# A change to a kernel

A Trainium2 kernel in Tile. Each change is traced through the code before it is run; then its result is given, and at the end why.

## The inputs

From the reference program:

~~~python
kernel_name = 'mk_adj_resnorm_d2_adj_512_afa544'
def setup_inputs(seed: int = 0):
    np.random.seed(seed)
    _w = jnp.asarray
    def _rec_inputs():
        import jax
        import jax.numpy as jnp
        _gk = jax.random.key(seed)
        x = -0.0002928 + 1 * jax.random.normal(jax.random.fold_in(_gk, 1), (64, 256, 512), jnp.float32)
        _a = jax.random.bernoulli(jax.random.fold_in(_gk, 2), 0.125, (256, 256))
        _af = _a.astype(jnp.float32)
        adj = _af
        return x, adj
    x, adj = _rec_inputs()
    def _L0_gnn_setup():
        import jax, jax.numpy as jnp
        import numpy as np
        B, N, D, H = (4, 2048, 512, 8)
        HD = D // H
        key = jax.random.key(seed)
        ks = jax.random.split(key, 10)
        x = jax.random.normal(ks[0], (B, N, D), dtype=jnp.float32)
        adj = (jax.random.uniform(ks[1], (N, N)) < 0.1).astype(jnp.float32)
        s = 1.0 / np.sqrt(D)
        Wq = jax.random.normal(ks[2], (D, D), dtype=jnp.float32) * s
        Wk = jax.random.normal(ks[3], (D, D), dtype=jnp.float32) * s
        Wv = jax.random.normal(ks[4], (D, D), dtype=jnp.float32) * s
        Wo = jax.random.normal(ks[5], (D, D), dtype=jnp.float32) * s
        bq = jnp.zeros((D,), jnp.float32)
        bk = jnp.zeros((D,), jnp.float32)
        bv = jnp.zeros((D,), jnp.float32)
        bo = jnp.zeros((D,), jnp.float32)
        return {'x': x, 'adj': adj, 'Wq': Wq, 'bq': bq, 'Wk': Wk, 'bk': bk, 'Wv': Wv, 'bv': bv, 'Wo': Wo, 'bo': bo}
    _L0_gnn_all = _L0_gnn_setup()
    _L0_gnn_in = {k: v for k, v in _L0_gnn_all.items() if k in ('Wq', 'bq', 'Wk', 'bk', 'Wv', 'bv', 'Wo', 'bo', )}
    del _L0_gnn_all
    def _L1_gnn_setup():
        import jax, jax.numpy as jnp
        import numpy as np
        B, N, D, O = (8, 4096, 512, 512)
        key = jax.random.key(seed)
        k1, k2, k3, k4 = jax.random.split(key, 4)
        x = jax.random.normal(k1, (B, N, D), dtype=jnp.float32)
        adj = jax.random.uniform(k2, (N, N), dtype=jnp.float32)
        weight = jax.random.normal(k3, (D, O), dtype=jnp.float32) * 0.02
        bias = jax.random.normal(k4, (O,), dtype=jnp.float32) * 0.02
        return {'x': x, 'adj': adj, 'weight': weight, 'bias': bias}
    _L1_gnn_all = _L1_gnn_setup()
    _L1_gnn_in = {k: v for k, v in _L1_gnn_all.items() if k in ('weight', 'bias', )}
    del _L1_gnn_all
    return {
        "x": x,
        "adj": adj,
        "L0_gnn_Wq": _L0_gnn_in["Wq"],
        "L0_gnn_bq": _L0_gnn_in["bq"],
        "L0_gnn_Wk": _L0_gnn_in["Wk"],
        "L0_gnn_bk": _L0_gnn_in["bk"],
        "L0_gnn_Wv": _L0_gnn_in["Wv"],
        "L0_gnn_bv": _L0_gnn_in["bv"],
        "L0_gnn_Wo": _L0_gnn_in["Wo"],
        "L0_gnn_bo": _L0_gnn_in["bo"],
        "L1_gnn_weight": _L1_gnn_in["weight"],
        "L1_gnn_bias": _L1_gnn_in["bias"],
    }
~~~

## The kernel

This version passes the check below.

~~~python
import math
from contextlib import ExitStack
import concourse.bass as bass
import concourse.tile as tile
from concourse import mybir
from concourse.masks import make_identity
F32 = mybir.dt.float32
F32R = mybir.dt.float32r
I32 = mybir.dt.int32
AF = mybir.ActivationFunctionType
OP = mybir.AluOpType
AX = mybir.AxisListType
P = 128
H = 8
EPS = 1e-5
FINE = 4096.0
MASKED = -1000000000.0
RANGE = 1e15
def tile_adj_resnorm(tc, x, adj, wq, bq, wk, bk, wv, bv, wo, bo, w1, b1, out):
    good = fast(tc, x, adj, wq, bq, wk, bk, wv, bv, wo, bo, w1, b1, out)
    with tc.If(good < P):
        general(tc, x, adj, wq, bq, wk, bk, wv, bv, wo, bo, w1, b1, out)
def fast(tc, x, adj, wq, bq, wk, bk, wv, bv, wo, bo, w1, b1, out):
    nc = tc.nc
    B, N, D = x.shape
    HD = D // H
    DC = D // P
    NC = N // P
    NP = B // 2
    HF = D // 2
    assert B % 2 == 0 and B > 2 and D == 512 and N == 256 and HD == 64
    qscale = 1.0 / math.sqrt(HD)
    xc = x.rearrange("(t b) (c p) d -> t b c p d", b=2, p=P)
    xb = x.rearrange("(t b) (m i) (d q j) -> t d q i (b m) j", b=2, i=32, d=DC, q=4)
    xr = x.rearrange("(t b) (c p) d -> t p b c d", b=2, p=P)
    outr = out.rearrange("(t b) (c p) d -> t b p c d", b=2, p=P)
    ctx = ExitStack()
    pool = lambda name, bufs, **kw: ctx.enter_context(tc.tile_pool(name=name, bufs=bufs, **kw))
    cpool = pool("consts", 1)
    xpool = pool("xp", 1)
    stage = pool("stage", 4)
    parts = pool("parts", 4)
    chunks = pool("chunks", 3)
    differences = pool("differences", 4)
    wring = pool("wr", 6)
    scratch = pool("scratch", 1, space=bass.MemoryType.DRAM)
    rpool = pool("rp", 2)
    one = pool("one", 1)
    qk = pool("qk", 3)
    four = pool("four", 4)
    small = pool("small", 2)
    ps_at = pool("ps_at", 4, space=bass.MemoryType.PSUM)
    ps_mm = pool("ps_mm", 4, space=bass.MemoryType.PSUM)
    XC, R, XF, XG, XL, XD, Q, K, V, E, SM, O, HL, Y, ST, CP, CUT = ({} for _ in range(17))
    def load_x(p, i):
        if p < NP:
            t = XC[p, i] = stage.tile([P, D], F32, name="x")
            for q in range(4):
                nc.sync.dma_start(t[q * 32:(q + 1) * 32].rearrange("i (m j) -> i m j", j=32), xb[p, i, q])
    def load_r(p):
        if p < NP:
            t = rpool.tile([P, 2, NC, D], F32, name="r")
            nc.sync.dma_start(t, xr[p])
            R[p] = [t[:, b] for b in range(2)]
    ones = cpool.tile([P, 32], F32, name="ones")
    nc.gpsimd.memset(ones, 1.0)
    for i in range(4):
        t = XC[0, i] = four.tile([P, D], F32, name="v")
        nc.sync.dma_start(t, xc[0, i // 2, i % 2])
    ident = one.tile([P, P], F32, name="zc")
    make_identity(nc, ident)
    def by_partition(b, name):
        t = cpool.tile([P, DC], F32, name=name)
        nc.sync.dma_start(t, b.rearrange("(c p) -> p c", p=P))
        return t
    def on_all(b, name):
        t = cpool.tile([P, D], F32, name=name)
        nc.sync.dma_start(t, b.partition_broadcast(P))
        return t
    SOURCE = dict(v=wv, q=wq, k=wk, o=wo, l=w1)
    WP, SCRATCH, RAW = {}, {}, {}
    STREAM = [(name, p, i) for w in range(1, NP - 1) for name, p in
              (("o", w - 1), ("v", w + 1), ("q", w + 1), ("k", w + 1),
               *([("l", w - 1)] if w < NP - 2 else [("o", w), ("l", w - 1)])) for i in range(3)]
    def load_w(n=1):
        for _ in range(n):
            if STREAM:
                name, p, i = STREAM.pop(0)
                t = wring.tile([P, DC, D], F32R, name="wr")
                nc.gpsimd.dma_start(t, SCRATCH[name, i])
                WP[name, p, i] = t
    def raw_weight(name, tiles, queue):
        for i in range(3):
            SCRATCH[name, i] = scratch.tile([P, DC, D], F32, name=f"{name}{i}")
        n = DC // len(tiles)
        for i, t in enumerate(tiles):
            for k in range(n):
                RAW[name, i * n + k] = t[:, k]
            w = SOURCE[name][i * n * P:(i + 1) * n * P]
            if name == "o":
                for a in range(n):
                    queue.dma_start(t[:, a], w.rearrange("(h a i) e -> a h i e", h=4, a=2)[a])
            else:
                queue.dma_start(t, w.rearrange("(c p) e -> p c e", p=P))
    def split_w(name, k):
        if name == "l":
            high, low = (chunks.tile([P, D], F32R, name=n) for n in ("chigh", "clow"))
            diff = differences.tile([P, D], F32R, name="cdiff")
        else:
            high, low, diff = (parts.tile([P, D], F32R, name=n) for n in ("high", "low", "diff"))
        cut = one.tile([P, D], F32, name="cut")
        cut_low(RAW[name, k], cut, low)
        difference(RAW[name, k], low, diff)
        nc.scalar.activation(high, cut, AF.Copy)
        nc.scalar.activation(low, low.bitcast(F32), AF.Copy, scale=FINE)
        nc.scalar.activation(diff, diff.bitcast(F32), AF.Copy, scale=-1 / FINE)
        for i, part in enumerate((high, low, diff)):
            nc.sync.dma_start(SCRATCH[name, i][:, k], part.bitcast(F32))
    LOADS = [(1 + n // 4, n % 4) for n in range(4 * NP - 4)]
    def load_next():
        if LOADS:
            load_x(*LOADS.pop(0))
    def cut_low(a, cut, low):
        nc.vector.tensor_scalar(cut.bitcast(I32), a.bitcast(I32), -int(FINE), None, op0=OP.bitwise_and)
        nc.vector.tensor_tensor(low, a, cut, op=OP.subtract)
    def difference(a, low, diff):
        nc.vector.scalar_tensor_tensor(diff, low.bitcast(F32), -(FINE + 1), a, op0=OP.mult, op1=OP.add)
    raw_weight("v", [four.tile([P, 2, D], F32, name="o") for _ in range(2)], nc.scalar)
    nc.scalar.activation(small.tile([P, 1], F32, name="table"), ones[:, 0:1], AF.Exp)
    whole = lambda: [rpool.tile([P, DC, D], F32, name="r")]
    raw_weight("q", whole(), nc.sync)
    bq_s, bk_s = by_partition(bq, "bq"), by_partition(bk, "bk")
    raw_weight("k", whole(), nc.sync)
    adj_s = one.tile([P, NC, N], F32, name="sm")
    nc.sync.dma_start(adj_s, adj.rearrange("(c p) m -> p c m", p=P))
    for _ in range(4):
        load_next()
    bv_s = cpool.tile([P, DC], F32, name="bv")
    for d in range(DC):
        nc.sync.dma_start(bv_s[:, d:d + 1], bv.rearrange("(g h a i u) -> g a h i u", h=4, a=2, i=32, u=1)[d // 2, d % 2])
    bo_s, b1_s = on_all(bo, "bo"), on_all(b1, "b1")
    power = cpool.tile([P, 4], F32, name="power")
    nc.gpsimd.memset(power, -0.5)
    adjT = cpool.tile([P, NC, N], F32R, name="adjT")
    mask = adjT.bitcast(F32)
    acc = cpool.tile([P, N // 32], F32, name="acc")
    def adj_t():
        pt = ps_mm.tile([P, NC, N], F32, name="mm")
        for mc in range(NC):
            for c in range(NC):
                nc.tensor.transpose(pt[:, mc, c * P:(c + 1) * P], adj_s[:, c, mc * P:(mc + 1) * P], ident)
        nc.vector.tensor_copy(adjT, pt)
        square = one.tile([P, NC, N], F32, name="vc")
        nc.vector.tensor_tensor(square, adj_s, adj_s, op=OP.mult)
        nc.vector.tensor_tensor(square, square, adj_s, op=OP.not_equal)
        nc.vector.memset(acc, 0.0)
        nc.vector.tensor_reduce(acc[:, 0:1], square, AX.XY, OP.max)
        nc.vector.tensor_scalar(acc, acc, RANGE * RANGE, None, op0=OP.mult)
    def bv_wo():
        wide = one.tile([P, DC, P], F32, name="vc")
        nc.vector.tensor_copy(wide, bv_s[:, :, None].to_broadcast([P, DC, P]))
        pm = ps_mm.tile([P, D], F32, name="mm")
        for d in range(DC):
            nc.tensor.matmul(pm, wide[:, d, :], RAW["o", d], start=d == 0, stop=d == DC - 1)
        nc.vector.tensor_tensor(bo_s, bo_s, pm, op=OP.add)
    due = []
    def later(n, f, *args):
        due.append([n, f, args])
    def tick():
        for d in due:
            d[0] -= 1
        ready = [d for d in due if d[0] <= 0]
        due[:] = [d for d in due if d[0] > 0]
        for _, f, args in ready:
            f(*args)
    BANKS = {}
    DEEP = [("l", NP - 3, 1), ("l", NP - 3, 3)] + [(n, p, j) for n in "ol" for p in (NP - 2, NP - 1) for j in (1, 3)]
    DEEP.remove(("o", NP - 2, 1))
    def x_t(p, i):
        xs = XC.pop((p, i))
        if p == 0:
            pt = ps_mm.tile([P, DC, P], F32, name="mm")
            if i == 0:
                for d in range(DC):
                    if d % 2 == 0:
                        t = qk.tile([P, 2, D], F32, name="kT")
                    XF[p, d] = t[:, d % 2]
            for d in range(DC):
                nc.tensor.transpose(pt[:, d, :], xs[:, d * P:(d + 1) * P], ident)
            for d in range(DC):
                to = XF[p, d][:, i * P:(i + 1) * P]
                if d % 2:
                    nc.scalar.activation(to, pt[:, d], AF.Copy)
                else:
                    nc.vector.tensor_copy(to, pt[:, d])
        else:
            if p > 1:
                XF[p, i] = xpool.tile([P, D], F32, name="xT")
                XC[p, i] = xs
            elif i % 2 == 0:
                t = four.tile([P, 2, D], F32, name="o")
                XF[p, i], XF[p, i + 1] = t[:, 0], t[:, 1]
            nc.vector.transpose(XF[p, i], xs)
            if p == 1:
                load_next()
    def x_parts(p, k):
        XG[p, k], XL[p, k] = (parts.tile([P, D], F32R, name=n) for n in ("high", "low"))
        cut_low(XF[p, k], XC[p, k], XL[p, k])
        later(1, x_high, p, k)
    def x_diff(p, k):
        XD[p, k] = parts.tile([P, D], F32R, name="diff")
        difference(XF.pop((p, k)), XL[p, k], XD[p, k])
    def x_high(p, k):
        nc.scalar.activation(XG[p, k], XC.pop((p, k)), AF.Copy)
        load_next()
    def chunk_parts(name, p, j):
        a = (O if name == "o" else Y)[p, j // 2][:, j % 2].rearrange("p k i -> p (k i)")
        cut = one.tile([P, D], F32, name="cut")
        if (name, p, j) in DEEP:
            high, low, diff = (parts.tile([P, D], F32R, name=n) for n in ("high", "low", "diff"))
        else:
            high, low = (chunks.tile([P, D], F32R, name=n) for n in ("chigh", "clow"))
            diff = differences.tile([P, D], F32R, name="cdiff")
        cut_low(a, cut, low)
        difference(a, low, diff)
        CP[name, p, j] = high, low, diff
        CUT[name, p, j] = cut
        later(1, chunk_high, name, p, j)
    def chunk_high(*chunk):
        if chunk in CUT:
            nc.scalar.activation(CP[chunk][0], CUT.pop(chunk), AF.Copy)
    def operands(name, p, j, i, k):
        if (name, p, i) in WP:
            w = WP[name, p, i][:, k]
            rows = CP[name, p, j][i][:, k * P:(k + 1) * P] if name in "ol" else (XG, XL, XD)[i][p, k]
        else:
            w, rows = RAW[name, k], XF[p, k]
        if name in "vqk":
            return (rows[:, j * P:(j + 1) * P], w) if name == "v" else (w[:, j * P:(j + 1) * P], rows)
        return rows, w
    def part_product(pm, name, p, j, i):
        begins = (name, p, 1) in WP
        for k in range(DC):
            nc.tensor.matmul(pm, *operands(name, p, j, i, k), start=k == 0 and i == begins, stop=k == DC - 1,
                             skip_group_check=True)
    def near(name, p, j):
        chunk_high(name, p, j)
        pm = BANKS[name, p, j] = ps_mm.tile([P, D], F32, name="mm")
        if (name, p, 1) in WP:
            part_product(pm, name, p, j, 1)
        part_product(pm, name, p, j, 0)
        if (name, p, 1) in WP:
            nc.scalar.activation(pm, pm, AF.Copy, scale=1 + 1 / FINE)
    def far(name, p, j):
        pm = BANKS.pop((name, p, j))
        if (name, p, 2) in WP:
            part_product(pm, name, p, j, 2)
        b, c = divmod(j, 2)
        if name in "ol":
            r = R[p][b][:, c]
            if p < NP - 2:
                if j == 0:
                    ST[p, name] = small.tile([P, 4], F32, name="sums")
                nc.vector.scalar_tensor_tensor(r, pm, 1.0, r, op0=OP.mult, op1=OP.add, accum_out=ST[p, name][:, j:j + 1])
                if j == 3:
                    norm(p, name)
            else:
                nc.vector.tensor_tensor(r, r, pm, op=OP.add)
                norm_tile(p, name, j)
        elif name == "v":
            if c == 0:
                V[p, b] = four.tile([P, NC, D], F32, name="v")
            nc.scalar.activation(V[p, b][:, c], pm, AF.Copy)
        else:
            T, bias = (K, bk_s) if name == "k" else (Q, bq_s)
            if c == 0:
                T[p, b] = qk.tile([P, 2, 2, N], F32, name=name + "T")
            nc.scalar.activation(T[p, b][:, c].rearrange("p b i -> p (b i)"), pm, AF.Identity, bias=bias[:, j:j + 1])
    UNITS = [(g, b) for g in range(2) for b in range(2)]
    def scores(p, u):
        g, b = UNITS[u]
        for kc in range(NC):
            sc = [ps_at.tile([P, 2, N], F32, name="at") for s in range(2)]
            for a in range(2):
                for s in range(2):
                    r = slice(s * HD, (s + 1) * HD)
                    nc.tensor.matmul(sc[s][:, a, :], K[p, g][r, a, b, kc * P:(kc + 1) * P], Q[p, g][r, a, b, :],
                                     start=True, stop=True)
            e = E[p, u, kc] = one.tile([P, 2, 2, N], F32, name=f"e{kc}")
            for s in range(2):
                nc.scalar.activation(e[:, s], sc[s], AF.Exp, scale=qscale)
            later(1 + kc, masked, p, u, kc)
    def masked(p, u, kc):
        e = E[p, u, kc].rearrange("p s a n -> p (s a) n")
        nc.vector.tensor_tensor(e, e, mask[:, kc:kc + 1, :].to_broadcast([P, 4, N]), op=OP.mult)
        if kc:
            later(1, summed, p, u)
    def summed(p, u):
        sm = SM[p, u] = one.tile([P, 2, 2, N], F32, name="sm")
        nc.vector.tensor_tensor(sm, E[p, u, 0], E[p, u, 1], op=OP.add)
    def values(p, u):
        g, b = UNITS[u]
        if g == 0:
            O[p, b] = four.tile([P, NC, DC, P], F32, name="o")
        while (p, u) not in SM:
            tick()
        e = [E.pop((p, u, kc)) for kc in range(NC)]
        sm = SM.pop((p, u))
        at = ps_at.tile([P, 2, N], F32, name="at")
        for h in range(4):
            nc.tensor.matmul(at[h * 32:(h + 1) * 32, 0, :], ones, sm[:, h % 2, h // 2, :], start=True, stop=True)
        zc = one.tile([P, N], F32, name="zc")
        nc.scalar.activation(zc, at[:, 0, :], AF.Copy)
        at = ps_at.tile([P, 2, N], F32, name="at")
        for a in range(2):
            for kc in range(NC):
                for h in range(4):
                    col = g * HF + h * HD + a * 32
                    nc.tensor.matmul(at[h * 32:(h + 1) * 32, a, :], V[p, b][:, kc, col:col + 32],
                                     e[kc][:, h % 2, h // 2, :], start=kc == 0, stop=kc == NC - 1)
        vc = one.tile([P, 2, N], F32, name="vc")
        nc.scalar.activation(vc, at, AF.Copy)
        divided(p, u, vc, zc)
    def divided(p, u, vc, zc):
        g, b = UNITS[u]
        z = one.tile([P, N], F32, name="z")
        nc.vector.transpose(z, zc)
        z1 = z.rearrange("p (j k) -> p j k", k=32)[:, :, 0]
        rz = small.tile([P, N // 32], F32, name="rz")
        nc.vector.reciprocal(rz, z1)
        rs = one.tile([P, N], F32, name="zc")
        nc.vector.transpose(rs, rz[:, :, None].to_broadcast([P, N // 32, 32]))
        nc.vector.tensor_tensor(O[p, b][:, :, 2 * g:2 * g + 2].rearrange("p c a i -> p a c i"),
                                vc.rearrange("p a (c i) -> p a c i", c=NC),
                                rs.rearrange("p (c i) -> p c i", c=NC)[:, None].to_broadcast([P, 2, NC, P]), op=OP.mult)
        seen = small.tile([P, N // 32], F32, name="seen")
        nc.gpsimd.tensor_tensor(seen, rz, z1, op=OP.add)
        nc.gpsimd.tensor_tensor(acc, acc, seen, op=OP.add)
    def biased(p, b, bias):
        nc.vector.tensor_tensor(R[p][b], R[p][b], bias[:, None, :].to_broadcast([P, NC, D]), op=OP.add)
    def with_bo(p, b):
        biased(p, b, bo_s)
    def norm(p, name):
        mean = small.tile([P, 4], F32, name="mean")
        nc.vector.tensor_scalar(mean, ST.pop((p, name)), -1 / D, None, op0=OP.mult)
        squares = small.tile([P, 4], F32, name="squares")
        for j in range(4):
            later(1 + j // 2, squared, p, j, mean, squares)
        later(2, inverse_roots, p, name, mean, squares)
    def squared(p, j, mean, squares):
        waste = one.tile([P, D], mybir.dt.bfloat16, name="z")
        nc.scalar.activation(waste, R[p][j // 2][:, j % 2], AF.Square, bias=mean[:, j:j + 1], accum_out=squares[:, j:j + 1])
    def inverse_roots(p, name, mean, squares):
        nc.vector.tensor_scalar(squares, squares, 1 / D, EPS, op0=OP.mult, op1=OP.add)
        rstd = small.tile([P, 4], F32, name="rstd")
        nc.gpsimd.tensor_tensor(rstd, squares, power, op=OP.pow)
        later(1, less_of, p, name, 0, mean, rstd)
    def norm_tile(p, name, j):
        st = small.tile([P, nc.vector.BN_STATS_DIM], F32, name="st")
        nc.vector.bn_stats(st, R[p][j // 2][:, j % 2])
        mv = small.tile([P, nc.vector.BN_AGGR_DIM], F32, name="mv")
        nc.vector.bn_aggr(mv, st)
        ve = small.tile([P, 1], F32, name="ve")
        nc.vector.tensor_scalar(ve, mv[:, 1:2], EPS, None, op0=OP.add)
        rstd = small.tile([P, 1], F32, name="rstd1")
        nc.gpsimd.tensor_tensor(rstd, ve, power[:, 0:1], op=OP.pow)
        mean = small.tile([P, 1], F32, name="mean1")
        nc.vector.tensor_scalar(mean, mv[:, 0:1], -1.0, None, op0=OP.mult)
        later(1, less_of, p, name, j, mean, rstd)
    def less_of(p, name, j, mean, rstd):
        n = rstd.shape[1]
        less = small.tile([P, n], F32, name=f"less{n}")
        nc.vector.tensor_tensor(less, mean, rstd, op=OP.mult)
        for i in range(n):
            later(1 + i // 2, normed, p, name == "l", j + i, rstd[:, i:i + 1], less[:, i:i + 1])
    def normed(p, layer, j, rstd, less):
        b, c = divmod(j, 2)
        r = R[p][b][:, c]
        nc.scalar.activation(r, r, AF.Identity, scale=rstd, bias=less)
        if layer and p >= NP - 2:
            nc.sync.dma_start(outr[p, b, :, c], r)
        elif layer and c:
            nc.sync.dma_start(outr[p, b], R[p][b])
        if layer and j == 3:
            R.pop(p)
            if p + 2 < NP - 1:
                load_r(p + 2)
        if layer == 0 and c and (b == 0 or p >= NP - 2):
            for half in range(2):
                later(1 + half, halves, p, b, half)
    def halves(p, b, half):
        if p < NP - 2 or b == 0:
            hl = one.tile([P, 2, NC, HF], F32R, name=f"hl{half}")
        else:
            hl = qk.tile([P, 2, NC, HF], F32R, name=("qT", "kT")[half])
        HL[p, b, half] = hl
        r = R[p][b][:, :, half * HF:(half + 1) * HF]
        nc.scalar.activation(hl[:, 0], r, AF.Copy)
        nc.vector.tensor_tensor(hl[:, 1], r, hl[:, 0].bitcast(F32), op=OP.subtract)
    def adj_x(p, i):
        b, half = divmod(i, 2)
        if half == 0:
            Y[p, b] = four.tile([P, NC, DC, P], F32, name="o")
        while (p, b, half) not in HL:
            tick()
        hl = HL.pop((p, b, half))
        pm = ps_mm.tile([P, 2, N], F32, name="mm")
        for j in range(2):
            for mc in range(NC):
                for i in range(2):
                    nc.tensor.matmul(pm[:, j, :], hl[:, i, mc, j * P:(j + 1) * P], adjT[:, mc, :],
                                     start=mc == 0 and i == 0, stop=mc == NC - 1 and i == 1)
        nc.scalar.activation(Y[p, b][:, :, 2 * half:2 * half + 2].rearrange("p c j i -> p j c i"), pm.rearrange("p j (c i) -> p j c i", c=NC), AF.Copy)
        if half:
            later(1, biased, p, b, b1_s)
        if p < NP - 2 and b == 0:
            later(1, halves, p, 1, half)
    LAGGED = []
    def caught_up(n=0):
        while len(LAGGED) > n:
            name, p, j = LAGGED.pop(0)
            far(name, p, j)
            if j == 3 and (name, p, 2) in WP:
                load_w()
    def block(name, p, j):
        near(name, p, j)
        if j == 3 and (name, p, 0) in WP:
            load_w(2)
        LAGGED.append((name, p, j))
        caught_up(2 if (name, p, 0) in WP else 0)
    def between(w):
        ahead, behind = w + 1, w - 1
        b = lambda name: [(block, name, behind if name in "ol" else ahead, j) for j in range(4)]
        v, q, k, o, l = (b(n) for n in "vqkol")
        c = lambda name, p: [(chunk_parts, name, p, j) for j in range(4)]
        y = [(adj_x, behind, i) for i in range(4)]
        bo_steps = [(with_bo, w, b) for b in range(2)]
        x_steps = [(x_t, w + 2, i) for i in range(4) if w + 2 < NP]
        x1 = [[s for f in (x_t, x_parts) for s in [(f, w + 2, i)] if w + 2 < NP] for i in range(4)]
        x2 = [[(x_diff, w + 2, i)] if w + 2 < NP else [] for i in range(4)]
        slot, f1 = [None], [(caught_up, 1)]
        f0 = [(caught_up,)]
        split = lambda name: [(split_w, name, i) for i in range(4)]
        mixed = lambda m, n: [s for pair in zip(m, n) for s in pair]
        halves_tiles = lambda: [one.tile([P, 2, D], F32, name=f"hl{i}") for i in range(2)]
        if w == -1:
            return [(x_t, 0, i) for i in range(4)] + mixed(v, split("v")) + mixed(q, split("q")) + [(adj_t,)] + \
                mixed(k, x_steps)
        if w == 0:
            raw_weight("o", halves_tiles(), nc.sync)
            x_all = [s for m, n in zip(x1, x2) for s in m + n]
            return slot + mixed(v, split("k")) + slot + q[:3] + split("o") + [(bv_wo,), (load_w, 3)] + \
                [(lambda: raw_weight("l", halves_tiles(), nc.sync),)] + slot + q[3:] + k[:2] + x_all[:6] + \
                [(load_r, 0)] + slot + k[2:] + x_all[6:] + split("l") + bo_steps + c("o", w)[:2] + [(load_w, 3), (load_r, 1)]
        co, cl = c("o", behind), c("l", behind)
        seq = slot + co[2:3] + o[:1] + f1 + co[3:] + o[1:2] + PENDING[:6] + o[2:] + PENDING[6:] + f1 + slot + f0 + v + q[:1] + slot + q[1:2] + f1 + \
            y[:1] + f0 + y[1:2] + q[2:3] + (cl[:2] if w < NP - 2 else []) + y[2:3] + f0 + y[3:] + q[3:] + \
            (cl[2:3] if w < NP - 2 else []) + k[:1] + bo_steps + slot + k[1:2]
        PENDING[:] = x1[3] + x2[3]
        if w == NP - 2:
            co = c("o", w)
            return seq + k[2:3] + co[:1] + k[3:] + co[1:2] + [(block, "o", w, 0)] + cl[:1] + [(block, "o", w, 1)] + cl[1:2]
        seq += k[2:] + x1[0] + l[:1] + f1 + x2[0] + x1[1] + x2[1] + l[1:2] + cl[3:] + \
            l[2:3] + c("o", w)[:1] + x1[2] + x2[2] + l[3:] + f1 + c("o", w)[1:2]
        return seq
    PENDING = []
    def slot(before, unit):
        if before[0] >= 0:
            values(*before)
        scores(*unit)
    def steps(seq, units):
        for step in seq:
            if step is None:
                before = units.pop(0)
                step = slot, before, units[0]
            f, *args = step
            f(*args)
            if f in (block, slot, adj_x, values, split_w):
                tick()
    def window(w):
        steps(between(w), [(w - 1, 3)] + [(w, u) for u in range(4)])
    def last_window():
        p, q = NP - 2, NP - 1
        for name, r in (("o", p), ("l", p - 1)):
            for i in range(3):
                for to in range(r + 1, NP):
                    WP[name, to, i] = WP[name, r, i]
        def rows_of_q():
            R[q] = [four.tile([P, NC, D], F32, name="v") for b in range(2)]
            for b in range(2):
                nc.sync.dma_start(R[q][b], xr[q][:, b])
        pairs = {"r": p - 1, "p": p, "q": q}
        def some(what):
            for word in what.split():
                if word == "slot":
                    yield None
                elif word == "f":
                    yield (caught_up,)
                elif word[0] == "y":
                    yield from ((caught_up,), *((adj_x, pairs[word[1]], 2 * int(word[2]) + i) for i in range(2)))
                else:
                    yield chunk_parts if word[0] == "c" else block, word[-3], pairs[word[-2]], int(word[-1])
        bo_steps = [(with_bo, q, b) for b in range(2)]
        seq = [None, (rows_of_q,), *some("cop2 cop3 lr0 clr2 lr1 clr3 op2 op3 f slot yp0 lr2 yp1"), *bo_steps,
               *some("slot coq0 coq1 lr3 clp0 clp1 oq0 oq1 f clp2 clp3 slot lp0 lp1 yq0"), (values, q, 3),
               *some("coq2 coq3 lp2 lp3 clq0 clq1 oq2 oq3 f lq0 lq1 yq1 clq2 clq3 lq2 lq3 f")]
        steps(seq, [(p, 3), (q, 0), (q, 2), (q, 1), (q, 3)])
        while due:
            tick()
    with tc.manual_schedule(engines={mybir.EngineType.PE, mybir.EngineType.DVE}):
        window(-1)
    with tc.manual_schedule(engines={mybir.EngineType.PE}):
        window(0)
    with tc.manual_schedule(engines={mybir.EngineType.PE, mybir.EngineType.Activation, mybir.EngineType.DVE}):
        for w in range(1, NP - 1):
            window(w)
    with tc.manual_schedule(engines={mybir.EngineType.PE}):
        last_window()
    good = one.tile([P, N // 32], F32, name="good")
    nc.vector.tensor_scalar(good, acc, RANGE, None, op0=OP.is_le)
    least = one.tile([P, 1], F32, name="least")
    nc.vector.tensor_reduce(least, good, AX.X, OP.min)
    count = ps_mm.tile([P, 1], F32, name="mm")
    nc.tensor.matmul(count[0:32], ones, least, start=True, stop=True)
    n_good = one.tile([1, 1], mybir.dt.int32, name="n_good")
    nc.vector.tensor_copy(n_good, count[0:1])
    got = nc.values_load(n_good[0:1, 0:1], min_val=0, max_val=P,
                         skip_runtime_bounds_check_because="it counts partitions")
    ctx.close()
    return got
def general(tc, x, adj, wq, bq, wk, bk, wv, bv, wo, bo, w1, b1, out):
    nc = tc.nc
    B, N, D = x.shape
    DC, NC, G, HG = D // P, N // P, 2, H // 2
    xr = x.rearrange("b (c p) d -> b p c d", p=P)
    outr = out.rearrange("b (c p) d -> b p c d", p=P)
    with ExitStack() as ctx:
        cpool = ctx.enter_context(tc.tile_pool(name="g_consts", bufs=1))
        work = ctx.enter_context(tc.tile_pool(name="g_work", bufs=1))
        small = ctx.enter_context(tc.tile_pool(name="g_small", bufs=2))
        ps_sc = ctx.enter_context(tc.tile_pool(name="g_sc", bufs=1, space=bass.MemoryType.PSUM))
        ps_mm = ctx.enter_context(tc.tile_pool(name="g_mm", bufs=2, space=bass.MemoryType.PSUM))
        ident = cpool.tile([P, P], F32, name="g_ident")
        make_identity(nc, ident)
        def weights(w, name):
            t = cpool.tile([P, DC, D], F32, name=name)
            nc.sync.dma_start(t, w.rearrange("(c p) e -> p c e", p=P))
            return t
        def on_all(b, name):
            t = cpool.tile([P, D], F32, name=name)
            nc.sync.dma_start(t, b.partition_broadcast(P))
            return t
        def by_partition(b, name):
            t = cpool.tile([P, DC], F32, name=name)
            nc.sync.dma_start(t, b.rearrange("(c p) -> p c", p=P))
            return t
        wq_s, wk_s, wv_s = weights(wq, "g_wq"), weights(wk, "g_wk"), weights(wv, "g_wv")
        wo_s, w1_s = weights(wo, "g_wo"), weights(w1, "g_w1")
        bq_s, bk_s = by_partition(bq, "g_bq"), by_partition(bk, "g_bk")
        bv_s, bo_s, b1_s = on_all(bv, "g_bv"), on_all(bo, "g_bo"), on_all(b1, "g_b1")
        adj_s = cpool.tile([P, NC, N], F32, name="g_adj")
        nc.sync.dma_start(adj_s, adj.rearrange("(c p) m -> p c m", p=P))
        mask = cpool.tile([P, NC, N], F32, name="g_mask")
        nc.vector.tensor_scalar(mask, adj_s, -1.0, 1.0, op0=OP.mult, op1=OP.add)
        nc.vector.tensor_scalar(mask, mask, MASKED, None, op0=OP.mult)
        adjT = cpool.tile([P, NC, N], F32, name="g_adjT")
        pt = ps_mm.tile([P, NC, N], F32, name="g_mm")
        for mc in range(NC):
            for c in range(NC):
                nc.tensor.transpose(pt[:, mc, c * P:(c + 1) * P], adj_s[:, c, mc * P:(mc + 1) * P], ident)
        nc.vector.tensor_copy(adjT, pt)
        power = cpool.tile([P, 1], F32, name="g_power")
        nc.gpsimd.memset(power, -0.5)
        def flipped(to, rows, c):
            pt = ps_mm.tile([P, DC, P], F32, name="g_mm")
            for d in range(DC):
                nc.tensor.transpose(pt[:, d, :], rows[:, c, d * P:(d + 1) * P], ident)
            nc.vector.tensor_copy(to[:, :, c * P:(c + 1) * P], pt)
        def product(left, right, n):
            pm = ps_mm.tile([P, n], F32, name="g_mm")
            for d in range(DC):
                nc.tensor.matmul(pm, left(d), right(d), start=d == 0, stop=d == DC - 1)
            return pm
        def layer_norm(y, res, pm):
            nc.vector.tensor_tensor(y, pm, res, op=OP.add)
            st = small.tile([P, nc.vector.BN_STATS_DIM], F32, name="g_st")
            nc.vector.bn_stats(st, y)
            mv = small.tile([P, nc.vector.BN_AGGR_DIM], F32, name="g_mv")
            nc.vector.bn_aggr(mv, st)
            ve = small.tile([P, 1], F32, name="g_ve")
            nc.vector.tensor_scalar(ve, mv[:, 1:2], EPS, None, op0=OP.add)
            rstd = small.tile([P, 1], F32, name="g_rstd")
            nc.gpsimd.tensor_tensor(rstd, ve, power, op=OP.pow)
            nc.vector.tensor_scalar(y, y, mv[:, 0:1], rstd, op0=OP.subtract, op1=OP.mult)
        with tc.For_i(0, B, 1) as i:
            X = work.tile([P, NC, D], F32, name="g_x")
            nc.sync.dma_start(X, xr[bass.ds(i, 1)].rearrange("o p c d -> p (o c) d"))
            XT = work.tile([P, DC, N], F32, name="g_xT")
            for c in range(NC):
                flipped(XT, X, c)
            QT = work.tile([P, DC, N], F32, name="g_qT")
            KT = work.tile([P, DC, N], F32, name="g_kT")
            for w, b, to in ((wq_s, bq_s, QT), (wk_s, bk_s, KT)):
                for c in range(DC):
                    pm = product(lambda d: w[:, d, c * P:(c + 1) * P], lambda d: XT[:, d, :], N)
                    nc.vector.tensor_scalar(to[:, c, :], pm, b[:, c:c + 1], None, op0=OP.add)
            nc.vector.tensor_scalar(QT, QT, 1.0 / math.sqrt(D // H), None, op0=OP.mult)
            V = work.tile([P, NC, D], F32, name="g_v")
            for c in range(NC):
                pm = product(lambda d: XT[:, d, c * P:(c + 1) * P], lambda d: wv_s[:, d, :], D)
                nc.vector.tensor_tensor(V[:, c, :], pm, bv_s, op=OP.add)
                nc.vector.tensor_tensor(X[:, c, :], X[:, c, :], bo_s, op=OP.add)
            O = work.tile([P, NC, D], F32, name="g_o")
            for c in range(NC):
                for g in range(G):
                    sc = ps_sc.tile([P, 2, HG // 2, N], F32, name="g_sc")
                    for a in range(HG // 2):
                        for s in range(2):
                            r = slice(s * 64, (s + 1) * 64)
                            nc.tensor.matmul(sc[:, s, a, :], QT[r, g * 2 + a, c * P:(c + 1) * P],
                                             KT[r, g * 2 + a, :], start=True, stop=True)
                    e = work.tile([P, HG, N], F32, name="g_e")
                    nc.vector.tensor_tensor(e, sc.rearrange("p s a n -> p (s a) n"),
                                            mask[:, c:c + 1, :].to_broadcast([P, HG, N]), op=OP.add)
                    top = small.tile([P, HG], F32, name="g_top")
                    nc.vector.tensor_reduce(top, e, AX.X, OP.max, negate=True)
                    total = small.tile([P, HG], F32, name="g_total")
                    for j in range(HG):
                        nc.scalar.activation(e[:, j, :], e[:, j, :], AF.Exp, bias=top[:, j:j + 1],
                                             accum_out=total[:, j:j + 1])
                    rs = small.tile([P, HG], F32, name="g_rs")
                    nc.vector.reciprocal(rs, total)
                    eT = work.tile([P, NC, HG, P], F32, name="g_eT")
                    for kc in range(NC):
                        pt = ps_mm.tile([P, HG, P], F32, name="g_mm")
                        for j in range(HG):
                            nc.tensor.transpose(pt[:, j, :], e[:, j, kc * P:(kc + 1) * P], ident)
                        nc.vector.tensor_copy(eT[:, kc], pt)
                    pv = ps_mm.tile([P, HG, 64], F32, name="g_mm")
                    for j in range(HG):
                        h = g * HG + 2 * (j % 2) + j // 2
                        for kc in range(NC):
                            nc.tensor.matmul(pv[:, j, :], eT[:, kc, j, :], V[:, kc, h * 64:(h + 1) * 64],
                                             start=kc == 0, stop=kc == NC - 1)
                    for j in range(HG):
                        h = g * HG + 2 * (j % 2) + j // 2
                        nc.vector.tensor_scalar(O[:, c, h * 64:(h + 1) * 64], pv[:, j, :], rs[:, j:j + 1], None,
                                                op0=OP.mult)
            for c in range(NC):
                flipped(XT, O, c)
            for c in range(NC):
                pm = product(lambda d: XT[:, d, c * P:(c + 1) * P], lambda d: wo_s[:, d, :], D)
                layer_norm(X[:, c, :], X[:, c, :], pm)
            for d in range(DC):
                pm = ps_mm.tile([P, N], F32, name="g_mm")
                for mc in range(NC):
                    nc.tensor.matmul(pm, X[:, mc, d * P:(d + 1) * P], adjT[:, mc, :], start=mc == 0,
                                     stop=mc == NC - 1)
                nc.vector.tensor_copy(QT[:, d, :], pm)
            for c in range(NC):
                nc.vector.tensor_tensor(X[:, c, :], X[:, c, :], b1_s, op=OP.add)
                pm = product(lambda d: QT[:, d, c * P:(c + 1) * P], lambda d: w1_s[:, d, :], D)
                layer_norm(V[:, c, :], X[:, c, :], pm)
            nc.sync.dma_start(outr[bass.ds(i, 1)].rearrange("o p c d -> p (o c) d"), V)
_INS = ['x', 'adj', 'L0_gnn_Wq', 'L0_gnn_bq', 'L0_gnn_Wk', 'L0_gnn_bk', 'L0_gnn_Wv', 'L0_gnn_bv',
        'L0_gnn_Wo', 'L0_gnn_bo', 'L1_gnn_weight', 'L1_gnn_bias']
_OUTS = [((64, 256, 512), 'float32')]
def kernel(**inputs):
    import numpy as _np
    import concourse.bacc as _bacc
    import concourse.tile as _tile
    from concourse import mybir as _mybir
    from concourse.bass_utils import run_bass_kernel_spmd as _run
    nc = _bacc.Bacc("TRN2", target_bir_lowering=False, num_devices=1)
    arrays, args = {}, []
    for name in _INS:
        a = _np.ascontiguousarray(inputs[name])
        arrays[f"in_{name}_dram"] = a
        args.append(nc.dram_tensor(f"in_{name}_dram", a.shape, _mybir.dt.from_np(a.dtype), kind="ExternalInput").ap())
    for i, (shape, dtype) in enumerate(_OUTS):
        dt = _mybir.dt.from_np(_np.dtype(dtype))
        args.append(nc.dram_tensor(f"out_{i}_dram", shape, dt, kind="ExternalOutput").ap())
    with _tile.TileContext(nc) as tc:
        tile_adj_resnorm(tc, *args)
    r = _run(nc, [arrays], core_ids=[0])
    got = tuple(r.results[0][f"out_{i}_dram"] for i in range(len(_OUTS)))
    return got[0]
~~~

## The check

Each version is built for the chip and then run in the instruction-level simulator with its race detector on. The run must end, and the outputs must be finite and agree with the reference within bounds. A version can fail by a data race, a semaphore race, a deadlock, NaN or inf, wrong values, a read of memory that it has not written, or a refusal by the build. The simulator fills memory that was never written with NaN and refuses most reads of bytes that still belong to an earlier tile. Tile gives a tile its slot at its first write; tiles of one tag take their slots in the order in which the code first writes them, while other ready work may be reordered; a deadlock over slots is found when the kernel is built. The race detector takes semaphore waits and drains, with what follows from them, as order. Queue order serves between TensorE's matmuls and transposes, except in the row-tile case below; on another engine it does not order a compute instruction's write after an earlier compute instruction's read, whatever the distance. It also counts as data races, when nothing orders them, two engines on one PSUM bank and 32-partition quadrant, reads included; two matmuls from different row tiles of one tiling mode into one bank and quadrant; and two Pool instructions in which different Q7 cores both read or both write the same 16 partitions, the cores being counted from each operand's start partition. A wait on an engine's compute instruction covers its earlier compute instructions. Most reads of SBUF or PSUM bytes last written under another tensor's name are refused, padding included.

## Change 1, to the kernel above

~~~diff
--- before.py
+++ after.py
@@ -174,7 +174,7 @@
         for _, f, args in ready:
             f(*args)
     BANKS = {}
-    DEEP = [("l", NP - 3, 1), ("l", NP - 3, 3)] + [(n, p, j) for n in "ol" for p in (NP - 2, NP - 1) for j in (1, 3)]
+    DEEP = [("o", NP - 2, 1)]
     DEEP.remove(("o", NP - 2, 1))
     def x_t(p, i):
         xs = XC.pop((p, i))
@@ -451,9 +451,9 @@
             x_all = [s for m, n in zip(x1, x2) for s in m + n]
             return slot + mixed(v, split("k")) + slot + q[:3] + split("o") + [(bv_wo,), (load_w, 3)] + \
                 [(lambda: raw_weight("l", halves_tiles(), nc.sync),)] + slot + q[3:] + k[:2] + x_all[:6] + \
-                [(load_r, 0)] + slot + k[2:] + x_all[6:] + split("l") + bo_steps + c("o", w)[:2] + [(load_w, 3), (load_r, 1)]
+                [(load_r, 0)] + slot + k[2:] + x_all[6:] + bo_steps + c("o", w)[:2] + [(load_w, 3), (load_r, 1)]
         co, cl = c("o", behind), c("l", behind)
-        seq = slot + co[2:3] + o[:1] + f1 + co[3:] + o[1:2] + PENDING[:6] + o[2:] + PENDING[6:] + f1 + slot + f0 + v + q[:1] + slot + q[1:2] + f1 + \
+        seq = slot + co[2:3] + o[:1] + f1 + co[3:] + o[1:2] + PENDING[:6] + o[2:] + PENDING[6:] + f1 + slot + f0 + (mixed(v, split("l")) if w == 1 else v) + q[:1] + slot + q[1:2] + f1 + \
             y[:1] + f0 + y[1:2] + q[2:3] + (cl[:2] if w < NP - 2 else []) + y[2:3] + f0 + y[3:] + q[3:] + \
             (cl[2:3] if w < NP - 2 else []) + k[:1] + bo_steps + slot + k[1:2]
         PENDING[:] = x1[3] + x2[3]
~~~

### Trace

1. The diff, hunk by hunk.
   - `DEEP` becomes `[("o", NP - 2, 1)]` and the next line removes that entry, so it is empty. Every `chunk_parts` now takes `chigh`/`clow` (pool `chunks`, 3 slots) and `cdiff` (4 slots), not `high`/`low`/`diff` of `parts`.
   - `split("l")` leaves the end of window 0.
   - In window 1 it becomes `mixed(v, split("l"))`. It reads `RAW["l", k]`, uses `cut`, `chigh`, `clow` and `cdiff`, and writes `SCRATCH["l", i]`.

2. Empty `DEEP`. B=64, so NP=32. Near the end of window 30 the order is co0(30), k3, co1(30), o(30,0), cl0(29), o(30,1), cl1(29); then come cop2, cop3, lr0, clr2, lr1, clr3, op2, op3. With three `chigh`/`clow` slots:
   - cl1 replaces cop0, freed by `near` of o(30,0), which is earlier.
   - cop2 replaces cop1, also already consumed.
   - cop3 replaces clr0, freed by lr0, which is written later. Is that a cycle? The last window fixes only PE order, and PE has lr0 before op3. lr0 needs clr0, not cop3, so DVE may wait there.
   - clr2 waits for lr1 and clr3 for op2; PE order lr0, lr1, op2, op3 serves both.

   `cdiff` is read in `far`: cop2 replaces cop0's and cop3 replaces cop1's, whose `far` comes with lr0 and lr1, which need neither cop2 nor cop3. No cycle shows in this stretch.

3. Are the scratch bytes of "l" written before they are loaded? `STREAM` for w=1 runs o0, v2, q2, k2, l0. Window 0 loads o and v. In window 1, o3 loads two q parts and `far` of o3 the third. v3 loads two k parts and `far` of v3 the last. The first "l" load is `load_w(2)` at q3, traced after all four splits. The DRAM tile dependency orders it.

4. Where do the raw "l" rows live? `halves_tiles` makes `one.tile([P, 2, D], F32, name=f"hl{i}")`. With n=2, `RAW["l",0]` and `RAW["l",1]` are in `hl0`, `RAW["l",2]` and `RAW["l",3]` in `hl1`. Pool `one` has one slot per tag. `halves` takes the same tags: `hl = one.tile([P, 2, NC, HF], F32R, name=f"hl{half}")` for p < NP-2. Does any `halves` run before the last split?

5. Window 1, behind=0, `PENDING` empty. The sequence is slot, co2, o0, f1, co3, o1, o2, o3, f1, slot, f0, v0, s0, v1, s1, v2, s2, v3, s3. `("o",0,0)` is in `WP`, so the lag is 2: o2 runs `far` of o0, o3 that of o1, f1 that of o2, and f0 that of o3. That last one has j == 3 and calls `norm(0, "o")`. `f in (block, slot, adj_x, values, split_w)` ticks after each v and each s:
   - v0: `squared` 0 and 1.
   - s0: `squared` 2 and 3, then `inverse_roots`, which queues `less_of` at 1.
   - v1: `less_of` queues `normed` 0 and 1 at 1, 2 and 3 at 2.
   - s1: `normed` 0 and 1. At j=1, c=1 and b=0, so `later(1 + half, halves, p, b, half)`.
   - v2: `halves(0, 0, 0)` takes `hl0`. Its old readers s0 and s1 are already traced.
   - s2: after `split_w("l", 2)`, the tick runs `halves(0, 0, 1)`, which takes `hl1`.
   - v3, then s3: `split_w("l", 3)` reads `RAW["l", 3]`, still the old `hl1`.

6. Can the new `hl1` wait for s3? Its first write is `nc.scalar.activation(hl[:, 0], r, AF.Copy)`. The one slot is released only after every access of the old tile, s3's `cut_low` and `difference` on DVE among them. Next, `halves` issues on DVE `nc.vector.tensor_tensor(hl[:, 1], r, hl[:, 0].bitcast(F32), ...)`, which reads the ACT output. Window 1 is in `tc.manual_schedule` with PE, Activation and DVE, so DVE keeps code order: this subtract precedes s3's `cut_low`.

   The ring is: ACT copy waits for the slot; the slot waits for s3 on DVE; s3 stands behind the subtract; the subtract waits for the ACT copy. Nothing breaks it.

7. Was this ring closed before the change? All four splits stood in window 0, before any `halves`, so both old tiles had their last readers ahead of the new tiles. The `chigh`, `clow` and `cdiff` slots in window 1 are not the trouble: the o chunks are consumed by f0, and each split's DMAs free the slots it used.

8. Weighing. Step 6 is a cycle fixed by code order, independent of timing, met while slots are assigned. No data is computed before it. The slack in step 2 and the load order in step 3 come later and show no fault. The forecast is a deadlock over the `hl1` slot, found when the kernel is built.

Verdict before the run: it deadlocks (chance of passing: 3 in 100).

### Result

The version deadlocked.

~~~text
DeadlockException: Deadlock detected!
Tile x_1617 (needed by I-1618, InstDMACopy from kernel.py::59) is waiting for a slot of tag 'x' (without tag= or offset=, a tile's tag is its name) of pool 'stage' (bufs=4); all of that tag's slots are held by x_847, x_853, x_973, x_979.
Tile r_1986 (needed by I-1987, InstDMACopy from kernel.py::63) is waiting for a slot of tag 'r' (without tag= or offset=, a tile's tag is its name) of pool 'rp' (bufs=2); all of that tag's slots are held by r_790, r_913.
Tile wr_1352 (needed by I-1353, InstDMACopy from kernel.py::90) is waiting for a slot of tag 'wr' (without tag= or offset=, a tile's tag is its name) of pool 'wr' (bufs=6); all of that tag's slots are held by wr_1052, wr_1054, wr_1130, wr_1243, wr_1245, wr_911.
Tile hl1_1230 (needed by I-1231, InstActivation from kernel.py::398) is waiting for a slot of tag 'hl1' (without tag= or offset=, a tile's tag is its name) of pool 'one' (bufs=1); all of that tag's slots are held by hl1_690.
Tile at_1327 (needed by I-1329, InstMatmult from kernel.py::287) is waiting for a slot of tag 'at' (without tag= or offset=, a tile's tag is its name) of pool 'ps_at' (bufs=4); all of that tag's slots are held by at_1282, at_1289, at_1318, at_1319.
If the tiles on a line above must be live at the same time, raise bufs= for their tag or give some of them another tag.
  line 683, in kernel: with _tile.TileContext(nc) as tc:
~~~

## Trying a fix

Step 6 found this fault: `hl1_1230`, needed by activation I-1231, waits for the one `hl1` slot of pool `one`, held by `hl1_690`, the raw "l" rows. A repair must trace `split_w("l", 3)` before `halves(0, 0, 1)`; putting all four splits before `v` does.

~~~diff
--- before.py
+++ after.py
@@ -454,5 +454,5 @@
                 [(load_r, 0)] + slot + k[2:] + x_all[6:] + bo_steps + c("o", w)[:2] + [(load_w, 3), (load_r, 1)]
         co, cl = c("o", behind), c("l", behind)
-        seq = slot + co[2:3] + o[:1] + f1 + co[3:] + o[1:2] + PENDING[:6] + o[2:] + PENDING[6:] + f1 + slot + f0 + (mixed(v, split("l")) if w == 1 else v) + q[:1] + slot + q[1:2] + f1 + \
+        seq = slot + co[2:3] + o[:1] + f1 + co[3:] + o[1:2] + PENDING[:6] + o[2:] + PENDING[6:] + f1 + slot + f0 + (split("l") if w == 1 else []) + v + q[:1] + slot + q[1:2] + f1 + \
             y[:1] + f0 + y[1:2] + q[2:3] + (cl[:2] if w < NP - 2 else []) + y[2:3] + f0 + y[3:] + q[3:] + \
             (cl[2:3] if w < NP - 2 else []) + k[:1] + bo_steps + slot + k[1:2]
~~~

After `f0` the four splits take ticks 1 to 4, which reach only `normed`; `halves` follows at v0 and v1, so every reader of the raw tiles is already traced. The three `chigh` slots go from consumed "o" chunks to the splits, whose DMAs free them. The remaining risk is the empty `DEEP`: in the last window some chunks wait for products that come later in the code, but PE order serves those without a ring. Chance of passing: 85 in 100.

The patched version passed the check.

The run confirms that tracing the four splits before `v` cures the fault for the check, with the empty `DEEP` kept; it was not run on a chip. "must" is too strong: a tag of their own for the raw rows, space allowing, would also break the ring. Given up is the interleaving of splits with `v`. Two splits behind each of v0 and v1 should also serve by the tick count, untried.

## Why change 1 failed

The rule comes from the code and the check: a one-slot tag passes on only after its old tile's last reader, and an engine under `manual_schedule` follows code order. Before the change, `split("l")` in window 0 put every raw read ahead of the first `halves`, which protected these lines. The stuck `x`, `r`, `wr` and `at` tiles are likely consequences.

On a chip. The build stops while the instructions are being ordered, so no program exists and nothing reaches a chip.

The trace in hindsight. The forecast of a deadlock was right. Steps 5 and 6 decided it: the tick recount holds. The message shows no `hl0` wait, as step 5 implies. It also lists held `wr` tiles with higher ids than `hl1_1230`, which fits the two loads of v3 being traced after that `halves`. The load count of step 3 and the slot sequence of step 2 recount correctly. The failing build stopped in the early windows and left step 2's doubt about the empty `DEEP` open; the patched version keeps the list empty and passes, so the check meets no cycle there.

To carry over. When readers of a tile move later in the code, find the tile that is next to take its slot, running any deferred calls tick by tick, and check whether an instruction that waits for that new tile precedes a moved reader on an engine held to code order.
